# A change to a kernel

A Trainium2 kernel in raw Bass. Each change is traced through the code before it is run; then its result is given, and at the end why.

## The inputs

From the reference program:

~~~python
kernel_name = 'mk_audio_tower_d1_tok_audfeat1024_r4_a05583'
~~~

The reference program's inputs, by name, type and shape:

~~~text
x: float32 [64, 125, 128]
L0_tok_W: float32 [256, 256]
L0_tok_b: float32 [256]
L0_tok_gamma: float32 [256]
L0_tok_beta: float32 [256]
L0_attn_Wq: float32 [256, 256]
L0_attn_Wk: float32 [256, 256]
L0_attn_Wv: float32 [256, 256]
L0_attn_Wo: float32 [256, 256]
L0_ffn_router_w: float32 [256, 4]
L0_ffn_router_b: float32 [4]
L0_ffn_w1: float32 [4, 256, 1024]
L0_ffn_w3: float32 [4, 256, 1024]
L0_ffn_w2: float32 [4, 1024, 256]
~~~

## The kernel

This version passes the check below. Parts that the changes do not touch are left out, as marked.

~~~python
from contextlib import ExitStack
import concourse.bass as bass
from concourse import mybir
F32 = mybir.dt.float32
F32R = mybir.dt.float32r
I32 = mybir.dt.int32
U32 = mybir.dt.uint32
ALU = mybir.AluOpType
ACT = mybir.ActivationFunctionType
AX = mybir.AxisListType
CLIPS, SEQ, HEADS, HD = 64, 64, 16, 16
DM = HEADS * HD
TOKENS = CLIPS * SEQ
TILE = 128
PAIRS = TOKENS // (2 * TILE)
EXPERTS, FF = 4, 1024
KC = DM // 128
R = 32
VW = HD + 1
BLOCK = 512
REGION = TOKENS + BLOCK
BLOCKS = (2 * TOKENS + EXPERTS * (BLOCK - 1)) // BLOCK
ROW = 264
# ... lines 24 to 59 left out
def wait(eng, sem, value):
    if not isinstance(value, int) or value > 0:
        eng.wait_ge(sem, value)
def wait_apart(eng, passed, sem, value):
    wait(eng, sem, value)
    eng.sem_inc(passed, 1)
# ... lines 66 to 76 left out
class Shared:
    def __init__(self, nc, ctx):
        def sb(name, shape, dt=F32):
            return ctx.enter_context(nc.sbuf_tensor(name, shape, dt))
# ... lines 81 to 85 left out
        self.scat_hi = ctx.enter_context(nc.semaphore("scat_hi"))
        self.scat_lo = ctx.enter_context(nc.semaphore("scat_lo"))
# ... lines 88 to 100 left out
def attention_phase(nc, patches, w_tok, vecs, w_qkv, w_o, w_r, consts, w13, w2, out, rows, shared):
    with ExitStack() as ctx:
        def sb(name, shape, dt=F32):
            return ctx.enter_context(nc.sbuf_tensor(name, shape, dt))
        def sem(name):
            return ctx.enter_context(nc.semaphore(name))
        K = sb("K", [128, NCONST])
        wtok = sb("wtok", [128, KC, DM])
# ... lines 109 to 117 left out
        def k(name):
            return K[:, C[name][0]:C[name][1]]
        pt = sb("pt", [128, 2, KC, 128])
# ... lines 121 to 123 left out
        mv1 = sb("mv1", [128, 2, 2])
        sd1 = sb("sd1", [128, 2])
        rs1 = sb("rs1", [128, 2])
        st2 = sb("st2", [128, 2, 6])
        mv2 = sb("mv2", [128, 2, 2])
        sd2 = sb("sd2", [128, 2])
        rs2 = sb("rs2", [128, 2])
        h = [sb(f"h{s}", [128, 2, DM]) for s in range(2)]
        held = [sb(f"held{s}", [128, 2, DM]) for s in range(2)]
        hn = sb("hn", [128, 2, DM])
        hnTh = sb("hnTh", [128, 2, KC, 128], F32R)
        hnTl = sb("hnTl", [128, 2, KC, 128], F32R)
# ... lines 136 to 141 left out
        tk = sb("tk", [128, 2, 8, 128])
# ... lines 143 to 151 left out
        prob = sb("prob", [128, 2, 1024])
        rden = sb("rden", [128, 2, 2, 4, 2])
        an = sb("an", [128, 2, 2, 8, HD])
        ath = sb("ath", [128, 2, 2, 2, 64], F32R)
        atl = sb("atl", [128, 2, 2, 2, 64], F32R)
        x2 = sb("x2", [128, 2, DM])
        st3 = sb("st3", [128, 2, 6])
        mv3 = sb("mv3", [128, 2, 2])
        sd3 = sb("sd3", [128, 2])
        rs3 = sb("rs3", [128, 2])
        xrow = [sb(f"xrow{s}", [128, 2, ROW]) for s in range(2)]
# ... lines 163 to 189 left out
        ihi = sb("ihi", [128, 2, 1], U32)
        ilo = sb("ilo", [128, 2, 1], U32)
# ... lines 192 to 205 left out
        PS = ctx.enter_context(nc.psum_tensor("PS", [128, 8, 512], F32))
        M0, M1, M2, M3, P0, D0, D1, P1 = (PS[:, n, :] for n in range(8))
        DB, PB = (D0, D1), (P0, P1)
        def at_bank(u):
            return P1[:, u * 256:(u + 1) * 256].rearrange("p (c g q) -> p c g q", c=2, g=2)
# ... lines 211 to 218 left out
        S = {n: sem(n) for n in names}
# ... lines 220 to 222 left out
        def _(sp):
# ... lines 224 to 230 left out
            def write_padding():
# ... lines 232 to 237 left out
                                     pad[:, 0:tiles, :]).then_inc(S["pad_out"], 16)
                sp.dma_start(rows[EXPERTS * REGION:EXPERTS * REGION + BLOCK, :].rearrange("(s p) n -> p s n", p=128),
                             pad[:, :, :]).then_inc(S["pad_out"], 16)
            def step(i, par, embed, front, att, back, route):
                if isinstance(i, int) and i == PAIRS:
                    write_padding()
                if embed and not (isinstance(i, int) and i < -1):
                    wait(sp, S["e_done"], i + 2)
                    sp.dma_start(pt[:, :, :, :], patches[i + 2]).then_inc(S["pt_in"], 16)
                if att:
                    wait(sp, S["h_ready"], i + 1)
                    wait(sp, S["x2_ready"], i - 1)
                    sp.dma_start(held[par][:, :, :], h[par][:, :, :]).then_inc(S[f"held_in{par}"], 16)
                if back:
                    wait(sp, S["x2_ready"], i)
                    sp.dma_start(out[bass.ds((i - 1) * 256, 256), :].rearrange("(u p) n -> p u n", p=128),
                                 x2[:, :, :]).then_inc(S["out_stored"], 16)
# ... lines 255 to 259 left out
            sp.wait_ge(S["out_stored"], 16 * PAIRS)
        @block.tensor
        def _(pe):
            pe.wait_ge(S["embed_in"], 16 * 3)
            def distances(a, u):
                if u == 1:
                    wait(pe, S["dist_ready"], 4 * a + 2)
                for j in range(8):
                    mm = pe.matmul(DB[j // 4][:, (j % 4) * 128:(j % 4 + 1) * 128], tk[:, u, j, :],
                                   tq[:, u, j, :, :].rearrange("p g q -> p (g q)"), start=True, stop=True)
                mm.then_inc(S["d_done"], 1)
            def densities(a, u, g):
                if u == 1:
                    wait(pe, S["den_ready"], 4 * a + 2)
                wait(pe, S["ybd_ready"], 4 * a + 4 - 2 * g)
                own = slice(g * 8, g * 8 + 8)
# ... lines 276 to 281 stand in the diff
                wait(pe, S["sq_ready"], 2 * f + u + 1)
                wait(pe, S["v_ready"], 4 * f + 2 * u + 2)
                for m in range(8):
                    mm = pe.transpose(PS[:, 2 * u + m // 4, (m % 4) * 128:(m % 4 + 1) * 128],
                                      aug[:, u, 1, 2 * m:2 * m + 2, :, :].rearrange("p a b c -> p (a b c)"),
                                      k("ident"))
                mm.then_inc(S["tk_done"], 1)
                if att:
                    wait(pe, S["dist_ready"], 4 * a + 3 + u)
                for m in range(8):
                    mm = pe.matmul(DB[u][:, m * 64:(m + 1) * 64],
                                   aug[:, u, 0, 2 * m:2 * m + 2, :, :].rearrange("p a b c -> p (a b c)"),
                                   k("fold"), start=True, stop=True)
                mm.then_inc(S["tq_done"], 1)
            def project(f, u):
                for bank, n0, n1, done in ((2 * u, 0, 2 * DM, "qk_done"), (2 * u + 1, 2 * DM, 3 * DM, "v_done")):
                    for t, (x, w) in enumerate(((hnTh, wqkvh), (hnTh, wqkvl), (hnTl, wqkvh))):
                        if t == 2 and u == 0 and bank == 0:
                            wait(pe, S["hnTl_ready"], f + 1)
                        for c in range(KC):
                            mm = pe.matmul(PS[:, bank, 0:n1 - n0], x[:, u, c, :], w[:, c, n0:n1],
                                           start=(t == 0 and c == 0), stop=(t == 2 and c == KC - 1))
# ... lines 304 to 327 stand in the diff
                    wait(pe, S["xs_ready"], i + 1 if att else PAIRS)
                    wait(pe, S["yl_ready"], i + 1 if att else PAIRS)
# ... lines 330 to 366 stand in the diff
                                              an[:, u, c, :, :].rearrange("p a b -> p (a b)"), k("ident"))
                    mm.then_inc(S["at_done"], 1)
                if att:
                    distances(a, 1)
                    densities(a, 1, 0)
                if back:
                    wait(pe, S["at_ready"], 2 * i)
# ... lines 374 to 382 stand in the diff
                if front:
                    transpose_factors(f, a, 0, att)
# ... lines 385 to 390 stand in the diff
                        wait(pe, S["den_ready"], 4 * a + 4)
                    for u in range(2):
                        for c in range(KC):
                            mm = pe.transpose(P1[:, (2 * u + c) * 128:(2 * u + c + 1) * 128],
                                              xrow[1 - par][:, u, c * 128:(c + 1) * 128], k("ident"))
                    mm.then_inc(S["xnt_done"], 1)
                    wait(pe, S["xnT_ready"], i)
                    for u in range(2):
                        for c in range(KC):
                            mm = pe.matmul(P1[:, u * 4:u * 4 + 4], xnT[:, u, c, :], wr[:, c, :],
                                           start=(c == 0), stop=(c == KC - 1))
# ... lines 402 to 407 stand in the diff
                                     k("ident"))
                    for u in range(2):
                        mm = pe.matmul(P0[:, 256:320], yb[:, u, :, :, :, :].rearrange("p s a b c -> p (s a b c)"),
                                       k("fold"), start=(u == 0), stop=(u == 1))
                    mm.then_inc(S["xy_done"], 1)
                if back:
# ... lines 414 to 416 left out
                    pe.matmul(P1[:, 16:24], k("tri"), msk, start=True, stop=True)
                    pe.matmul(P1[:, 24:32], k("ones"), msk, start=True, stop=True).then_inc(S["px_done"], 1)
            walk(pe, step)
        @block.vector
        def _(dve):
# ... lines 422 to 439 left out
            def stats(src, st, mv, p, n1, n2, ready, upto):
                dve.wait_ge(ready, upto)
                for u in range(2):
                    last = dve.bn_stats(st[:, u, :], src(u)).then_inc(S[n1], 1)
                wait_apart(dve, S["passed_dve"], S[n1], 2 * p + 2)
                for u in range(2):
                    last = dve.bn_aggr(mv[:, u, :], st[:, u, :]).then_inc(S[n2], 1)
            def inverse(sd, rs, p, n1, n2):
                dve.wait_ge(S[n1], p + 1)
                dve.reciprocal(rs[:, :], sd[:, :]).then_inc(S[n2], 1)
                dve.wait_ge(S[n2], p + 1)
            def densities(a, u):
                for n, half in enumerate((u == 0, u == 1)):
                    half = int(half)
                    dve.wait_ge(S["p_done"], 4 * a + 2 * u + n + 1)
                    if n == 0:
                        wait(dve, S["w_ready"], 2 * a - 1 + u)
                    dve.tensor_scalar(den[:, u, half * 512:(half + 1) * 512], PB[half][:, :], 1e-6, None,
                                      ALU.max).then_inc(S["den_ready"], 1)
            def add_density(a, u):
                dve.wait_ge(S["dist_ready"], 4 * a + 2 * u + 2)
                dve.wait_ge(S["den_ready"], 4 * a + 2 * u + 2)
                dve.tensor_tensor(dsum[:, u, :], dist[:, u, :], den[:, u, :], ALU.add).then_inc(S["dsum_ready"], 1)
            def probabilities(a, u):
                dve.wait_ge(S["e_ready"], 2 * a + u + 1)
                if u == 0:
                    wait(dve, S["av_done"], 2 * a)
                dve.tensor_tensor(prob[:, u, :], dist[:, u, :], den[:, u, :], ALU.mult).then_inc(S["w_ready"], 1)
            def normalise(b, u):
                dve.wait_ge(S["av_done"], 2 * b + u + 1)
                for g in range(2):
                    own = slice(64 * g, 64 * g + 64)
                    den_ps = PS[own, 1 + 2 * u:3 + 2 * u, 0:16 * VW].rearrange(
                        "p k (j c d e) -> p k j c d e", j=4, c=2, d=2)[:, :, :, :, g, HD]
                    dve.reciprocal(rden[own, u, :, :, :], den_ps).then_inc(S["rden_ready"], 1)
                if u == 0:
                    wait(dve, S["at_done"], b)
                for g in range(2):
                    own = slice(64 * g, 64 * g + 64)
                    dve.wait_ge(S["rden_ready"], 4 * b + 2 * u + g + 1)
                    for q in range(2):
                        o_ps = PS[own, 1 + 2 * u + q, 0:16 * VW].rearrange(
                            "p (j c d e) -> p j c d e", j=4, c=2, d=2)[:, :, :, g, 0:HD]
                        dst = an[own, u, :, 4 * q:4 * q + 4, :].rearrange("p c j e -> p j c e")
                        dve.tensor_tensor(dst, o_ps, rden[own, u, q, :, :].unsqueeze(3).to_broadcast([64, 4, 2, HD]),
                                          ALU.mult).then_inc(S["an_ready"], 1)
            def project_out(f, u, par):
                dve.wait_ge(S["v_done"], 2 * f + u + 1)
                for c in range(2):
                    own = slice(64 * c, 64 * c + 64)
                    dve.tensor_copy(v[1 - par][own, u, :, c, :, 0:HD],
                                    PS[own, 2 * u + 1, 0:DM].rearrange("p (j g e) -> p j g e", j=8, g=2))\
                       .then_inc(S["v_ready"], 1)
                dve.wait_ge(S["sq_ready"], 2 * f + u + 1)
                if u == 0:
                    wait(dve, S["xy_done"], f)
                dve.tensor_reduce(nrm[:, u, :, :].rearrange("p a b -> p (a b)"),
                                  sq[:, u, :].rearrange("p (a e) -> p a e", e=HD), AX.X, ALU.add)\
                   .then_inc(S["nrm_ready"], 1)
                dve.wait_ge(S["nrm_ready"], 2 * f + u + 1)
                dve.tensor_scalar(nrm[:, u, 0, :], nrm[:, u, 0, :], 0.25, None, ALU.mult).then_inc(S["nq_ready"], 1)
                dve.wait_ge(S["nq_ready"], 2 * f + u + 1)
                nq = nrm[:, u, 0, :].unsqueeze(2).to_broadcast([128, HEADS, 2])
                nk = nrm[:, u, 1, :].unsqueeze(2).to_broadcast([128, HEADS, 2])
                clip = k("clip").unsqueeze(1).to_broadcast([128, HEADS, 2])
                neg = k("negclip").unsqueeze(1).to_broadcast([128, HEADS, 2])
                dve.tensor_tensor(aug[:, u, 0, :, :, HD], nq, clip, ALU.mult).then_inc(S["aug_ready"], 1)
                dve.tensor_tensor(aug[:, u, 1, :, :, HD + 1], nk, clip, ALU.mult).then_inc(S["aug_ready"], 1)
                for copy in range(2):
                    dve.scalar_tensor_tensor(out=xb[:, u, copy, u, :, :].rearrange("p c h -> p h c"), in0=nk,
                                             scalar=1.0, in1=neg, op0=ALU.subtract, op1=ALU.mult)\
                       .then_inc(S["aug_ready"], 1)
                    dve.scalar_tensor_tensor(out=yb[:, u, copy, u, :, :].rearrange("p c h -> p h c"), in0=nq,
                                             scalar=1.0, in1=neg, op0=ALU.subtract, op1=ALU.mult)\
                       .then_inc(S["aug_ready"], 1)
            def gates(c, par):
                g0 = 5 * c
                dve.wait_ge(S["ex_ready"], c + 1)
                dve.tensor_tensor(mg[:, :, :], ex[:, :, :], mask[par][:, :, :], ALU.mult).then_inc(S["gate_step"], 1)
                dve.wait_ge(S["gate_step"], g0 + 1)
                dve.tensor_reduce(s2[:, :], mg[:, :, :], AX.X, ALU.add).then_inc(S["gate_step"], 1)
                dve.wait_ge(S["gate_step"], g0 + 2)
                dve.reciprocal(r2[:, :], s2[:, :]).then_inc(S["gate_step"], 1)
                dve.wait_ge(S["gate_step"], g0 + 3)
                dve.tensor_tensor(xrow[par][:, :, DM:DM + 4], mg[:, :, :],
                                  r2[:, :].unsqueeze(2).to_broadcast([128, 2, 4]), ALU.mult).then_inc(S["gate_step"], 1)
                dve.tensor_copy(xrow[par][:, :, DM + 4:DM + 5], tokno[:, :].unsqueeze(2)).then_inc(S["gate_step"], 1)
                dve.wait_ge(S["gate_step"], g0 + 5)
                dve.tensor_scalar(tokno[:, :], tokno[:, :], 256.0, None, ALU.add).then_inc(S["tok_step"], 1)
# ... lines 529 to 538 stand in the diff
                    dve.wait_ge(S["const_in"], 16 * 4)
                    dve.tensor_scalar(wqkv[:, :, 0:DM], wqkv[:, :, 0:DM], -2.0, None, ALU.mult).then_inc(S["init_ready"], 1)
                    dve.wait_ge(S["init_ready"], 6)
                    dve.tensor_copy(wqkvh[:, :, :], wqkv[:, :, :]).then_inc(S["init_ready"], 1)
                    dve.tensor_copy(woh[:, :, :], wo[:, :, :]).then_inc(S["init_ready"], 1)
                    dve.wait_ge(S["init_ready"], 8)
                    dve.tensor_tensor(wqkvl[:, :, :], wqkv[:, :, :], wqkvh[:, :, :].bitcast(F32), ALU.subtract)\
                       .then_inc(S["init_ready"], 1)
# ... lines 547 to 598 stand in the diff
                                      rbias[:, :].unsqueeze(1).to_broadcast([128, 2, 4]), ALU.add).then_inc(S["lg_ready"], 1)
                    dve.wait_ge(S["lg_ready"], i)
                    g0 = 4 * b
# ... lines 602 to 609 left out
                    dve.tensor_tensor(gt[:, :, :, :].rearrange("p u i j -> p u (i j)"),
                                      gt[:, :, :, :].rearrange("p u i j -> p u (i j)"),
                                      k("after").unsqueeze(1).to_broadcast([128, 2, 16]), ALU.mult).then_inc(S["gt_ready"], 1)
                    dve.tensor_tensor(ge[:, :, :, :].rearrange("p u i j -> p u (i j)"),
                                      ge[:, :, :, :].rearrange("p u i j -> p u (i j)"),
                                      k("before").unsqueeze(1).to_broadcast([128, 2, 16]), ALU.mult).then_inc(S["ge_ready"], 1)
                    dve.wait_ge(S["gt_ready"], 4 * b + 3)
                    dve.wait_ge(S["ge_ready"], 4 * b + 3)
                    dve.tensor_tensor(gt[:, :, :, :], gt[:, :, :, :], ge[:, :, :, :], ALU.add).then_inc(S["gt_ready"], 1)
                    dve.wait_ge(S["rk_ready"], 2 * b + 1)
                    wait(dve, S["ex_ready"], b)
                    dve.tensor_tensor(lm[:, :, :], lg[:, :, :], m1[:, :, :].to_broadcast([128, 2, 4]), ALU.subtract)\
                       .then_inc(S["lm_ready"], 1)
                    dve.wait_ge(S["gt_ready"], 4 * b + 4)
                    dve.tensor_reduce(rk[:, :, :].rearrange("p u e -> p (u e)"),
                                      gt[:, :, :, :].rearrange("p u i j -> p (u i) j"), AX.X, ALU.add)\
                       .then_inc(S["rk_ready"], 1)
                    dve.wait_ge(S["rk_ready"], 2 * b + 2)
                    wait(dve, S["slot_ready"], 2 * (i - 2))
                    dve.tensor_scalar(mask[1 - par][:, :, :], rk[:, :, :], 1.5, None, ALU.is_lt).then_inc(S["mask_ready"], 1)
# ... lines 630 to 648 stand in the diff
                       .then_inc(S["tkb_ready"], 1)
                    dve.wait_ge(S["xy_done"], f + 1)
                    if att:
                        dve.wait_ge(S["p_done"], 4 * a + 4)
                    xT = P0[:, 0:256].rearrange("p (u n) -> p u n", u=2)
                    yT = P0[:, 256:320]
# ... lines 655 to 657 left out
                    dve.wait_ge(S["xs_hi"], f + 1)
                    dve.tensor_tensor(xs[64:128, :, :], xT[64:128], xs[64:128, :, :].bitcast(F32), ALU.subtract)\
                       .then_inc(S["xs_ready"], 1)
# ... lines 661 to 666 stand in the diff
            def link(ins):
                n[0] += 1
                ins.then_inc(S["tab_step"], 1)
                dve.wait_ge(S["tab_step"], n[0])
            dve.wait_ge(S["slot_step"], 14 * (PAIRS - 1) + 4)
            link(dve.tensor_tensor(cnt[:, :], base[:, :], k("region"), ALU.subtract))
            link(dve.tensor_tensor(cmpb[:, :, :], cnt[:, :].unsqueeze(2).to_broadcast([128, 4, 9]),
                                   k("steps").unsqueeze(1).to_broadcast([128, 4, 9]), ALU.is_gt))
            link(dve.tensor_reduce(nb[:, :], cmpb[:, :, :], AX.X, ALU.add))
            link(dve.tensor_copy(cum[:, 0:1], nb[:, 0:1]))
            for e in range(1, 4):
                link(dve.tensor_tensor(cum[:, e:e + 1], cum[:, e - 1:e], nb[:, e:e + 1], ALU.add))
# ... lines 679 to 700 left out
        def _(act):
            act.wait_ge(S["embed_in"], 16 * 3)
            act.wait_ge(S["zero_ready"], 5)
            def deviation(mv, sd, p, eps, n1, n2, used):
                act.wait_ge(S[n1], 2 * p + 2)
                wait(act, S[used], p)
                act.activation(sd[:, :], mv[:, :, 1], ACT.Sqrt, bias=k(eps)).then_inc(S[n2], 1)
            def distances(a, u):
                act.wait_ge(S["d_done"], 2 * a + u + 1)
                for half in range(2):
                    if half == 0:
                        wait(act, S["w_ready"], 2 * a - 1 + u)
                    act.activation(dist[:, u, half * 512:(half + 1) * 512], DB[half][:, :], ACT.Relu)\
                       .then_inc(S["dist_ready"], 1)
# ... lines 715 to 718 left out
            def split(f, u):
                act.wait_ge(S["qk_done"], 2 * f + u + 1)
                wait(act, S["nrm_ready"], 2 * f + u - 1 if u else 2 * f)
                act.activation(sq[:, u, :], PS[:, 2 * u, :], ACT.Square).then_inc(S["sq_ready"], 1)
# ... lines 723 to 729 left out
            def weights(a, u):
                act.wait_ge(S["c_ready"], 2 * a + u + 1)
                act.activation(dist[:, u, :], dist[:, u, :], ACT.Ln).then_inc(S["ln_ready"], 1)
                act.wait_ge(S["ln_ready"], 2 * a + u + 1)
                act.activation(dist[:, u, :], dist[:, u, :], ACT.Exp, scale=-2.0).then_inc(S["e_ready"], 1)
            def factors(f, a, u, att):
                act.wait_ge(S["tk_done"], 2 * f + u + 1)
                if att and u == 0:
                    act.wait_ge(S["d_done"], 2 * a + 2)
                act.activation(tk[:, u, 0:4, :].rearrange("p a b -> p (a b)"), PS[:, 2 * u, :], ACT.Copy)\
                   .then_inc(S["tka_ready"], 1)
                act.wait_ge(S["tq_done"], 2 * f + u + 1)
                for g in range(2):
                    own = slice(64 * g, 64 * g + 64)
                    act.activation(tq[own, u, :, g, :], DB[u][own, :].rearrange("p (m q) -> p m q", m=8),
                                   ACT.Copy).then_inc(S["tq_ready"], 1)
# ... lines 746 to 759 stand in the diff
                if back:
                    act.wait_ge(S["at_done"], i)
                    wait(act, S["wo_done"], b)
                    for u in range(2):
                        act.activation(ath[:, u, :, :, :].rearrange("p g c q -> p c g q"), at_bank(u), ACT.Copy)\
                           .then_inc(S["at_ready"], 1)
                if att:
                    distances(a, 1)
                if back:
                    deviation(mv3, sd3, b, "eps_ln", "mv3_ready", "sd3_ready", "rs3_ready")
                if front:
                    split(f, 1)
                if back:
                    act.wait_ge(S["xnt_done"], i)
                    wait(act, S["lg_done"], b)
                    act.activation(xnT[:, :, :, :].rearrange("p a b c -> p (a b c)"), P1[:, :], ACT.Copy)\
                       .then_inc(S["xnT_ready"], 1)
# ... lines 777 to 790 stand in the diff
                    wait(act, S["gate_step"], 5 * b)
                    act.activation(ex[:, :, :], lm[:, :, :], ACT.Exp).then_inc(S["ex_ready"], 1)
                    act.wait_ge(S["px_done"], i)
# ... lines 794 to 799 stand in the diff
            pool.wait_ge(S["embed_in"], 16 * 3)
            pool.memset(pad[:, :, :], 0.0).then_inc(S["padzero_ready"], 1)
            for s in range(2):
                pool.memset(xrow[s][:, :, DM + 4:ROW], 0.0).then_inc(S["padzero_ready"], 1)
            pool.wait_ge(S["padzero_ready"], 3)
            pool.tensor_copy(pad[:, :, DM + 4:DM + 5], k("dump").unsqueeze(2)).then_inc(S["pad_ready"], 1)
            def add_roots(a, u):
                pool.wait_ge(S["ra_ready"], 2 * a + u + 1)
                pool.wait_ge(S["rb_ready"], 2 * a + u + 1)
                pool.tensor_tensor(dist[:, u, :], dist[:, u, :], dsum[:, u, :], ALU.add).then_inc(S["c_ready"], 1)
            def step(i, par, embed, front, att, back, route):
                g, f, a, b = i + 2, i + 1, i, i - 1
                if route:
                    c = i - 2
                    s0 = 14 * c
                    pool.wait_ge(S["px_ready"], c + 1)
# ... lines 816 to 827 left out
                    link(6, pool.tensor_tensor(t2[:, :, 0:1], mask[par][:, :, 0:1], mask[par][:, :, 1:2], ALU.add))
                    link(7, pool.tensor_tensor(t2[:, :, 1:2], t2[:, :, 0:1], mask[par][:, :, 2:3], ALU.add))
                    link(8, pool.tensor_tensor(t3[:, :, 0:1], slot[:, :, 1:2], mask[par][:, :, 0:1], ALU.mult))
                    link(9, pool.tensor_tensor(t3[:, :, 1:3], slot[:, :, 2:4], t2[:, :, :], ALU.mult))
                    link(10, pool.tensor_tensor(hi[:, :, :], t3[:, :, 0:1], t3[:, :, 1:2], ALU.add))
                    link(11, pool.tensor_tensor(hi[:, :, :], hi[:, :, :], t3[:, :, 2:3], ALU.add))
                    link(12, pool.tensor_tensor(t2[:, :, :], slot[:, :, 0:2], slot[:, :, 2:4], ALU.add))
                    link(13, pool.tensor_tensor(tot[:, :, :], t2[:, :, 0:1], t2[:, :, 1:2], ALU.add))
                    link(14, pool.tensor_tensor(lo[:, :, :], tot[:, :, :], hi[:, :, :], ALU.subtract))
                    wait(pool, S["scat_hi"], 32 * c)
                    wait_apart(pool, S["passed_pool"], S["scat_lo"], 32 * c)
                    pool.tensor_copy(ihi[:, :, :], hi[:, :, :]).then_inc(S["slot_ready"], 1)
                    pool.tensor_copy(ilo[:, :, :], lo[:, :, :]).then_inc(S["slot_ready"], 1)
# ... lines 841 to 846 stand in the diff
                        .then_inc(S["yg_ready"], 1)
                    pool.wait_ge(S["yg_ready"], g + 1)
                    wait(pool, S["hn_ready"], 2 * (g - 1))
                    if att:
# ... lines 851 to 866 stand in the diff
                        head = K[:, C["head"][0] + g * 8:C["head"][0] + g * 8 + 8].unsqueeze(2).to_broadcast([128, 8, 64])
                        for part, dst, ready in ((yh, ybdh, "yh_ready"), (yl, ybdl, "yl_ready")):
                            pool.wait_ge(S[ready], f + 1)
                            if att:
                                pool.wait_ge(S["p_done"], 4 * a + 4)
                            pool.tensor_tensor(dst[:, own, :], part[:, :].bitcast(F32).unsqueeze(1).to_broadcast([128, 8, 64]),
                                               head, ALU.mult).then_inc(S["ybd_ready"], 1)
            walk(pool, step)
def mixture_phase(nc, rows, w13, w2, consts, out, shared):
    with ExitStack() as ctx:
        def sb(name, shape, dt=F32):
            return ctx.enter_context(nc.sbuf_tensor(name, shape, dt))
        def sem(name):
            return ctx.enter_context(nc.semaphore(name))
        ident = sb("identb", [128, 128])
# ... lines 882 to 898 left out
        PS = ctx.enter_context(nc.psum_tensor("PB", [128, 8, 512], F32))
        names = """ident_in gsel_ready gsum_ready gate_ready tok_ready t_done xh_ready xl_ready wah_ready wal_ready wbh_ready
            wbl_ready h1_done h3_done act1_ready hid_ready hh_ready hl_ready o_done oy_act oy_dve added passed_pool""".split()
        S = {n: sem(n) for n in names}
# ... lines 903 to 960 left out
        def _(pe):
            pe.wait_ge(S["ident_in"], 16)
            def transpose_x(i):
# ... lines 964 to 966 left out
                for c in range(KC):
                    for r in range(4):
                        mm = pe.transpose(PS[:, T + c, r * 128:(r + 1) * 128], xg[:, r, c * 128:(c + 1) * 128],
                                          ident[:, :])
                mm.then_inc(S["t_done"], 1)
            def hidden(i, par, c):
# ... lines 973 to 977 left out
                for w, (bank, used, done) in enumerate(((H1, "act1_ready", "h1_done"), (H3, "hid_ready", "h3_done"))):
                    wait(pe, S[used], n - 1)
                    for m in range(KC):
                        for t, (a, b) in enumerate(((wah, xh[par]), (wah, xl[par]), (wal, xh[par]))):
                            mm = pe.matmul(PS[:, bank + c % 2, :], a[:, c, w, m, :], b[:, m, :],
                                           start=(m == 0 and t == 0), stop=(m == KC - 1 and t == 2))
                    mm.then_inc(S[done], 1)
            def output(i, c):
# ... lines 986 to 993 left out
                for r in range(4):
                    for t, (a, b) in enumerate(((hh, wbh), (hh, wbl), (hl, wbh))):
                        mm = pe.matmul(PS[:, O + r // 2, (r % 2) * DM:(r % 2 + 1) * DM],
# ... lines 997 to 1145 left out
def program(nc, patches, w_tok, vecs, w_qkv, w_o, w_r, w13, w2, consts, out):
    rows = nc.dram_tensor("rows", [EXPERTS * REGION + BLOCK, ROW], F32).ap()
# ... lines 1148 to 1187 left out
~~~

## The check

Each version is built for the chip and then run in the instruction-level simulator with its race detector on. The run must end, and the outputs must be finite and agree with the reference within bounds. A version can fail by a data race, a semaphore race, a deadlock, NaN or inf, wrong values, a read of memory that it has not written, or a refusal by the build. The simulator fills memory that was never written with NaN and refuses most reads of bytes that still belong to an earlier tile. The race detector takes semaphore waits and drains, with what follows from them, as order. Queue order serves between TensorE's matmuls and transposes, except in the row-tile case below; on another engine it does not order a compute instruction's write after an earlier compute instruction's read, whatever the distance. It also counts as data races, when nothing orders them, two engines on one PSUM bank and 32-partition quadrant, reads included; two matmuls from different row tiles of one tiling mode into one bank and quadrant; and two Pool instructions in which different Q7 cores both read or both write the same 16 partitions, the cores being counted from each operand's start partition. A wait on an engine's compute instruction covers its earlier compute instructions. Most reads of SBUF or PSUM bytes last written under another tensor's name are refused, padding included.

## Change 1, to the kernel above

~~~diff
--- before.py
+++ after.py
@@ -276,6 +276,15 @@
                 pe.matmul(PB[g][:, :], xs[:, u, :], ybdh[:, own, :].rearrange("p h q -> p (h q)"), start=True, stop=False)
                 pe.matmul(PB[g][:, :], xs[:, u, :], ybdl[:, own, :].rearrange("p h q -> p (h q)"), start=False, stop=True)\
                   .then_inc(S["p_done"], 1)
+            def attend(b, s, u):
+                wait(pe, S["v_ready"], 4 * (b + 1))
+                wait(pe, S["w_ready"], 2 * b + u + 1)
+                for j in range(8):
+                    bank = PS[:, 1 + 2 * u + j // 4, (j % 4) * 4 * VW:(j % 4 + 1) * 4 * VW]
+                    mm = pe.matmul(bank, prob[:, u, j * 128:(j + 1) * 128],
+                                   v[s][:, u, j, :, :, :].rearrange("p a b c -> p (a b c)"),
+                                   start=True, stop=True)
+                mm.then_inc(S["av_done"], 1)
             def transpose_factors(f, a, u, att):
                 wait(pe, S["aug_ready"], 6 * (2 * f + u + 1))
                 wait(pe, S["data_ready"], 2 * (2 * f + u + 1))
@@ -304,24 +313,6 @@
                     mm.then_inc(S[done], 1)
             def step(i, par, embed, front, att, back, route):
                 g, f, a, b = i + 2, i + 1, i, i - 1
-                if embed:
-                    wait(pe, S["pt_in"], 16 * (g + 1))
-                    wait(pe, S["y_ready"], g)
-                    wait(pe, S["tka_ready"], 2 * f - 1)
-                    for u in range(2):
-                        for c in range(KC):
-                            mm = pe.matmul(M0[:, u * DM:(u + 1) * DM], pt[:, u, c, :], wtok[:, c, :],
-                                           start=(c == 0), stop=(c == KC - 1))
-                    mm.then_inc(S["e_done"], 1)
-                if front:
-                    wait(pe, S["hn_ready"], 2 * f + 2)
-                    wait(pe, S["px_ready"], i - 1)
-                    wait(pe, S["den_ready"], 4 * i)
-                    for u in range(2):
-                        for c in range(KC):
-                            mm = pe.transpose(P1[:, (2 * u + c) * 128:(2 * u + c + 1) * 128],
-                                              hn[:, u, c * 128:(c + 1) * 128], k("ident"))
-                    mm.then_inc(S["ht_done"], 1)
                 if att or back:
                     wait(pe, S["tka_ready"], 2 * (i + 1) if att else 2 * PAIRS)
                     wait(pe, S["tkb_ready"], 2 * (i + 1) if att else 2 * PAIRS)
@@ -330,37 +321,39 @@
                 if att:
                     wait(pe, S["tq_ready"], 4 * a + 4)
                     distances(a, 0)
-                    if front:
-                        wait(pe, S["hnTl_ready"], f + 1)
-                    else:
-                        wait(pe, S["px_ready"], i - 1)
+                    wait(pe, S["px_ready"], i - 1)
                     densities(a, 0, 1)
                     densities(a, 0, 0)
                 if back:
-                    wait(pe, S["v_ready"], 4 * i)
-                    for u in range(2):
-                        wait(pe, S["w_ready"], 2 * b + u + 1)
-                        if u == 1 and att:
-                            wait(pe, S["den_ready"], 4 * a + 2)
-                        for j in range(8):
-                            bank = PS[:, 1 + 2 * u + j // 4, (j % 4) * 4 * VW:(j % 4 + 1) * 4 * VW]
-                            mm = pe.matmul(bank, prob[:, u, j * 128:(j + 1) * 128],
-                                           v[1 - par][:, u, j, :, :, :].rearrange("p a b c -> p (a b c)"),
-                                           start=True, stop=True)
-                        mm.then_inc(S["av_done"], 1)
+                    attend(b, 1 - par, 0)
+                if front:
+                    wait(pe, S["hn_ready"], 2 * f + 2)
+                    if att:
+                        wait(pe, S["den_ready"], 4 * a + 2)
+                    for u in range(2):
+                        for c in range(KC):
+                            mm = pe.transpose(P1[:, (2 * u + c) * 128:(2 * u + c + 1) * 128],
+                                              hn[:, u, c * 128:(c + 1) * 128], k("ident"))
+                    mm.then_inc(S["ht_done"], 1)
+                if back:
+                    if att:
+                        wait(pe, S["den_ready"], 4 * a + 2)
+                    attend(b, 1 - par, 1)
                 if front:
                     wait(pe, S["hnT_ready"], f + 1)
                     if isinstance(i, int) and i < 0:
                         pe.wait_ge(S["const_in"], 16 * 4)
                         pe.wait_ge(S["init_ready"], 10)
-                    if embed:
-                        wait(pe, S["y_ready"], g + 1)
                     if back:
                         wait(pe, S["an_ready"], 8 * b + 4)
                     project(f, 0)
                 if back:
                     wait(pe, S["an_ready"], 8 * i)
                     wait(pe, S["px_ready"], i - 1)
+                    if front:
+                        wait(pe, S["hnTl_ready"], f + 1)
+                    if att:
+                        wait(pe, S["den_ready"], 4 * a + 2)
                     for u in range(2):
                         for c in range(2):
                             mm = pe.transpose(P1[:, (2 * u + c) * 128:(2 * u + c + 1) * 128],
@@ -374,9 +367,9 @@
                     wait(pe, S["atl_ready"], 2 * i)
                     for u in range(2):
                         for t, (x, w) in enumerate(((ath, woh), (ath, wol), (atl, woh))):
-                            for g in range(2):
-                                mm = pe.matmul(M2[:, u * DM:(u + 1) * DM], x[:, u, g, :, :].rearrange("p c q -> p (c q)"),
-                                               w[:, g, :], start=(t == 0 and g == 0), stop=(t == 2 and g == 1))
+                            for half in range(2):
+                                mm = pe.matmul(M2[:, u * DM:(u + 1) * DM], x[:, u, half, :, :].rearrange("p c q -> p (c q)"),
+                                               w[:, half, :], start=(t == 0 and half == 0), stop=(t == 2 and half == 1))
                     mm.then_inc(S["wo_done"], 1)
                 if att:
                     densities(a, 1, 1)
@@ -385,6 +378,14 @@
                     if back:
                         wait(pe, S["x2_ready"], i)
                     project(f, 1)
+                if embed:
+                    wait(pe, S["pt_in"], 16 * (g + 1))
+                    wait(pe, S["den_ready"], 4 * f)
+                    for u in range(2):
+                        for c in range(KC):
+                            mm = pe.matmul(P0[:, u * DM:(u + 1) * DM], pt[:, u, c, :], wtok[:, c, :],
+                                           start=(c == 0), stop=(c == KC - 1))
+                    mm.then_inc(S["e_done"], 1)
                 if back:
                     wait(pe, S["xn_ready"], 2 * i)
                     if att:
@@ -402,6 +403,8 @@
                     mm.then_inc(S["lg_done"], 1)
                 if front:
                     transpose_factors(f, a, 1, att)
+                    if embed:
+                        wait(pe, S["y_ready"], g + 1)
                     wait_apart(pe, S["passed_pe"], S["den_ready"], 4 * a + 4 if att else 0)
                     for u in range(2):
                         pe.transpose(P0[:, u * 128:(u + 1) * 128], xb[:, u, :, :, :, :].rearrange("p s a b c -> p (s a b c)"),
@@ -529,10 +532,59 @@
                 dve.wait_ge(S["tok_step"], c + 1)
             def step(i, par, embed, front, att, back, route):
                 g, f, a, b = i + 2, i + 1, i, i - 1
+                if front:
+                    stats(lambda u: h[1 - par][:, u, :], st2, mv2, f, "st2_ready", "mv2_ready", S["h_ready"], f + 1)
+                if front:
+                    inverse(sd2, rs2, f, "sd2_ready", "rs2_ready")
+                    wait(dve, S["ht_done"], f)
+                    for u in range(2):
+                        dve.tensor_scalar(hn[:, u, :], h[1 - par][:, u, :], mv2[:, u, 0:1], rs2[:, u:u + 1],
+                                          ALU.subtract, ALU.mult).then_inc(S["hn_ready"], 1)
+                if att:
+                    densities(a, 0)
+                    add_density(a, 0)
+                if back:
+                    normalise(b, 0)
+                if front:
+                    dve.wait_ge(S["hnT_ready"], f + 1)
+                    dve.tensor_tensor(hnTl[:, :, :, :].rearrange("p a b c -> p (a b c)"), P1[:, :],
+                                      hnTh[:, :, :, :].rearrange("p a b c -> p (a b c)").bitcast(F32), ALU.subtract)\
+                       .then_inc(S["hnTl_ready"], 1)
+                if back:
+                    normalise(b, 1)
+                if route:
+                    gates(i - 2, par)
+                if back:
+                    for u in range(2):
+                        dve.wait_ge(S["at_ready"], 2 * b + 2)
+                        dve.tensor_tensor(atl[:, u, :, :, :].rearrange("p g c q -> p c g q"), at_bank(u),
+                                          ath[:, u, :, :, :].bitcast(F32).rearrange("p g c q -> p c g q"), ALU.subtract)\
+                           .then_inc(S["atl_ready"], 1)
+                if front:
+                    project_out(f, 0, par)
+                if back:
+                    dve.wait_ge(S["wo_done"], i)
+                    wait(dve, S["out_stored"], 16 * (i - 1))
+                    dve.wait_ge(S[f"held_in{1 - par}"], 8 * (b - 1 + par) + 16)
+                    dve.tensor_tensor(x2[:, :, :], M2[:, :].rearrange("p (u n) -> p u n", u=2), held[1 - par][:, :, :],
+                                      ALU.add).then_inc(S["x2_ready"], 1)
+                    stats(lambda u: x2[:, u, :], st3, mv3, b, "st3_ready", "mv3_ready", S["x2_ready"], i)
+                if back:
+                    inverse(sd3, rs3, b, "sd3_ready", "rs3_ready")
+                    wait(dve, S["scat_hi"], 32 * (i - 2))
+                    wait(dve, S["scat_lo"], 32 * (i - 2))
+                    for u in range(2):
+                        dve.tensor_scalar(xrow[1 - par][:, u, 0:DM], x2[:, u, :], mv3[:, u, 0:1], rs3[:, u:u + 1],
+                                          ALU.subtract, ALU.mult).then_inc(S["xn_ready"], 1)
+                if att:
+                    densities(a, 1)
+                    add_density(a, 1)
+                if front:
+                    project_out(f, 1, par)
                 if embed:
                     dve.wait_ge(S["e_done"], g + 1)
                     wait(dve, S["yg_ready"], g)
-                    dve.tensor_tensor(y[:, :, :], M0[:, :].rearrange("p (u n) -> p u n", u=2),
+                    dve.tensor_tensor(y[:, :, :], P0[:, :].rearrange("p (u n) -> p u n", u=2),
                                       vec[:, 0:1, :].to_broadcast([128, 2, DM]), ALU.add).then_inc(S["y_ready"], 1)
                     stats(lambda u: y[:, u, :], st1, mv1, g, "st1_ready", "mv1_ready", S["y_ready"], g + 1)
                 if isinstance(i, int) and i < -1:
@@ -547,52 +599,11 @@
                     dve.tensor_tensor(wol[:, :, :], wo[:, :, :], woh[:, :, :].bitcast(F32), ALU.subtract)\
                        .then_inc(S["init_ready"], 1)
                 if front:
-                    dve.wait_ge(S["hnT_ready"], f + 1)
-                    dve.tensor_tensor(hnTl[:, :, :, :].rearrange("p a b c -> p (a b c)"), P1[:, :],
-                                      hnTh[:, :, :, :].rearrange("p a b c -> p (a b c)").bitcast(F32), ALU.subtract)\
-                       .then_inc(S["hnTl_ready"], 1)
-                if att:
-                    densities(a, 0)
-                    add_density(a, 0)
-                if back:
-                    normalise(b, 0)
-                    normalise(b, 1)
-                if embed:
-                    inverse(sd1, rs1, g, "sd1_ready", "rs1_ready")
-                    for u in range(2):
-                        dve.tensor_scalar(y[:, u, :], y[:, u, :], mv1[:, u, 0:1], rs1[:, u:u + 1], ALU.subtract,
-                                          ALU.mult).then_inc(S["yn_ready"], 1)
-                if route:
-                    gates(i - 2, par)
-                if back:
-                    for u in range(2):
-                        dve.wait_ge(S["at_ready"], 2 * b + 2)
-                        dve.tensor_tensor(atl[:, u, :, :, :].rearrange("p g c q -> p c g q"), at_bank(u),
-                                          ath[:, u, :, :, :].bitcast(F32).rearrange("p g c q -> p c g q"), ALU.subtract)\
-                           .then_inc(S["atl_ready"], 1)
-                if front:
-                    project_out(f, 0, par)
-                if back:
-                    dve.wait_ge(S["wo_done"], i)
-                    wait(dve, S["out_stored"], 16 * (i - 1))
-                    dve.wait_ge(S[f"held_in{1 - par}"], 8 * (b - 1 + par) + 16)
-                    dve.tensor_tensor(x2[:, :, :], M2[:, :].rearrange("p (u n) -> p u n", u=2), held[1 - par][:, :, :],
-                                      ALU.add).then_inc(S["x2_ready"], 1)
-                    stats(lambda u: x2[:, u, :], st3, mv3, b, "st3_ready", "mv3_ready", S["x2_ready"], i)
-                if back:
-                    inverse(sd3, rs3, b, "sd3_ready", "rs3_ready")
-                    wait(dve, S["scat_hi"], 32 * (i - 2))
-                    wait(dve, S["scat_lo"], 32 * (i - 2))
-                    for u in range(2):
-                        dve.tensor_scalar(xrow[1 - par][:, u, 0:DM], x2[:, u, :], mv3[:, u, 0:1], rs3[:, u:u + 1],
-                                          ALU.subtract, ALU.mult).then_inc(S["xn_ready"], 1)
-                if att:
-                    densities(a, 1)
-                    add_density(a, 1)
-                if front:
-                    project_out(f, 1, par)
-                if embed:
-                    stats(lambda u: h[par][:, u, :], st2, mv2, g, "st2_ready", "mv2_ready", S["h_ready"], g + 1)
+                    dve.wait_ge(S["tk_done"], 2 * f + 1)
+                    if att:
+                        dve.wait_ge(S["d_done"], 2 * a + 2)
+                    dve.tensor_copy(tk[:, 0, 4:8, :], M1[:, :].rearrange("p (m n) -> p m n", m=4))\
+                       .then_inc(S["tkb_ready"], 1)
                 if back:
                     dve.wait_ge(S["lg_done"], i)
                     dve.tensor_tensor(lg[:, :, :], P1[:, 0:8].rearrange("p (u e) -> p u e", u=2),
@@ -630,19 +641,10 @@
                     dve.tensor_copy(ge[:, 0, 0, 0:1], k("one")).then_inc(S["ge_ready"], 1)
                     dve.wait_ge(S["ge_ready"], 4 * b + 4)
                 if embed:
-                    inverse(sd2, rs2, g, "sd2_ready", "rs2_ready")
-                    wait(dve, S["ht_done"], g)
-                    for u in range(2):
-                        dve.tensor_scalar(hn[:, u, :], h[par][:, u, :], mv2[:, u, 0:1], rs2[:, u:u + 1],
-                                          ALU.subtract, ALU.mult).then_inc(S["hn_ready"], 1)
-                if att:
-                    probabilities(a, 0)
-                if front:
-                    dve.wait_ge(S["tk_done"], 2 * f + 1)
-                    if att:
-                        dve.wait_ge(S["d_done"], 2 * a + 2)
-                    dve.tensor_copy(tk[:, 0, 4:8, :], M1[:, :].rearrange("p (m n) -> p m n", m=4))\
-                       .then_inc(S["tkb_ready"], 1)
+                    inverse(sd1, rs1, g, "sd1_ready", "rs1_ready")
+                    for u in range(2):
+                        dve.tensor_scalar(y[:, u, :], y[:, u, :], mv1[:, u, 0:1], rs1[:, u:u + 1], ALU.subtract,
+                                          ALU.mult).then_inc(S["yn_ready"], 1)
                 if front:
                     dve.wait_ge(S["tk_done"], 2 * f + 2)
                     dve.tensor_copy(tk[:, 1, 4:8, :], M3[:, :].rearrange("p (m n) -> p m n", m=4))\
@@ -661,6 +663,7 @@
                     dve.wait_ge(S["yh_ready"], f + 1)
                     dve.tensor_tensor(yl[:, :], yT, yh[:, :].bitcast(F32), ALU.subtract).then_inc(S["yl_ready"], 1)
                 if att:
+                    probabilities(a, 0)
                     probabilities(a, 1)
             walk(dve, step)
             n = [0]
@@ -746,14 +749,15 @@
             def step(i, par, embed, front, att, back, route):
                 g, f, a, b = i + 2, i + 1, i, i - 1
                 if front:
+                    deviation(mv2, sd2, f, "eps_ln", "mv2_ready", "sd2_ready", "rs2_ready")
+                if att:
+                    distances(a, 0)
+                if front:
                     act.wait_ge(S["ht_done"], f + 1)
                     wait(act, S["v_done"], 2 * f)
                     act.activation(hnTh[:, :, :, :].rearrange("p a b c -> p (a b c)"), P1[:, :], ACT.Copy)\
                        .then_inc(S["hnT_ready"], 1)
-                if embed:
-                    deviation(mv1, sd1, g, "eps_tok", "mv1_ready", "sd1_ready", "rs1_ready")
-                if att:
-                    distances(a, 0)
+                if att:
                     roots(a, 0)
                 if front:
                     split(f, 0)
@@ -777,14 +781,10 @@
                 if att:
                     roots(a, 1)
                 if embed:
-                    deviation(mv2, sd2, g, "eps_ln", "mv2_ready", "sd2_ready", "rs2_ready")
+                    deviation(mv1, sd1, g, "eps_tok", "mv1_ready", "sd1_ready", "rs1_ready")
                 act.preload_act_table_set("natural_log_exp_and_others")
                 if front:
                     factors(f, a, 0, att)
-                if att:
-                    weights(a, 0)
-                    weights(a, 1)
-                if front:
                     factors(f, a, 1, att)
                 if back:
                     act.wait_ge(S["lm_ready"], i)
@@ -794,6 +794,9 @@
                     wait(act, S["slot_ready"], 2 * b)
                     act.activation(px[:, :, :, :].rearrange("p a b c -> p (a b c)"), P1[:, 16:32], ACT.Copy)\
                        .then_inc(S["px_ready"], 1)
+                if att:
+                    weights(a, 0)
+                    weights(a, 1)
             walk(act, step)
         @block.gpsimd
         def _(pool):
@@ -841,6 +844,16 @@
                     pool.wait_ge(S["slot_ready"], 2 * c + 2)
                 if att:
                     add_roots(a, 0)
+                if route:
+                    if isinstance(c, int) and c == PAIRS - 1:
+                        pool.wait_ge(S["pad_out"], 16 * (2 * EXPERTS + 1))
+                    wait_apart(pool, S["passed_pool"], S["gate_step"], 5 * c + 5)
+                    for u in range(2):
+                        for ix, done in ((ihi, "scat_hi"), (ilo, "scat_lo")):
+                            pool.indirect_dma_start(rows[:, :], bass.IndirectOffsetOnAxis(ap=ix[:, u, :], axis=0),
+                                                    xrow[par][:, u, :], None).then_inc(S[done], 16)
+                if att:
+                    add_roots(a, 1)
                 if embed:
                     pool.wait_ge(S["yn_ready"], 2 * g + 2)
                     pool.tensor_tensor(yg[:, :, :], y[:, :, :], vec[:, 1:2, :].to_broadcast([128, 2, DM]), ALU.mult)\
@@ -851,16 +864,6 @@
                         wait(pool, S[f"held_in{par}"], 8 * (a - par) + 16)
                     pool.tensor_tensor(h[par][:, :, :], yg[:, :, :], vec[:, 2:3, :].to_broadcast([128, 2, DM]),
                                        ALU.add).then_inc(S["h_ready"], 1)
-                if route:
-                    if isinstance(c, int) and c == PAIRS - 1:
-                        pool.wait_ge(S["pad_out"], 16 * (2 * EXPERTS + 1))
-                    wait_apart(pool, S["passed_pool"], S["gate_step"], 5 * c + 5)
-                    for u in range(2):
-                        for ix, done in ((ihi, "scat_hi"), (ilo, "scat_lo")):
-                            pool.indirect_dma_start(rows[:, :], bass.IndirectOffsetOnAxis(ap=ix[:, u, :], axis=0),
-                                                    xrow[par][:, u, :], None).then_inc(S[done], 16)
-                if att:
-                    add_roots(a, 1)
                 if front:
                     for g in (1, 0):
                         own = slice(g * 8, g * 8 + 8)
~~~

### Trace

1. Hunks in order.
 - PE gains `attend(b, s, u)`: `prob`, `v`, banks 1–2 (u=0) or 3–4 (u=1), `av_done`.
 - PE loses the early embed matmul (M0) and the early `hn` transposes (P1).
 - PE: the `px_ready` wait becomes unconditional under att. attend 0, `hn` transposes into P1, then attend 1. The P1 waits before the `an` transposes grow.
 - PE: the `g` loop in the output projection becomes `half`.
 - PE: embed matmul goes into P0 after `project(f, 1)`. A `y_ready` wait comes before the `xb` transposes.
 - DVE: stats, inverse and `hn` move one step later, to index f on `h[1 - par]`. `hnTl` sits between the two normalise calls. y comes from P0. `tk` u=0 copy moves earlier, y normalisation and `probabilities(a, 0)` later.
 - ACT: deviation of mv2 to the step start, mv1 after roots, weights to the end.
 - Pool: scatter and `add_roots(a, 1)` ahead of the embed part.

2. Name scope. Is `g` still i+2 where the new PE embed uses it? The old `for g in range(2)` in step would have left 1. The diff renames it `half`, and `distances`, `densities` and `project` have their own scopes. In Pool, `for g in (1, 0)` comes after the embed part. Closed by `for half in range(2)`.

3. P0 under embed. Bank 4 has these users in one step: densities half 0, attend u=1 (`1 + 2 * u + j // 4` = 4), the embed matmul, and the xb/yb group.
 - i=-2, g=0: `den_ready` 4f=-4, skipped; the bank is unused.
 - i=-1, g=1: `den_ready` 0, skipped. DVE read P0 for y(0) in the previous step. PE has already passed `hn_ready` 2, which DVE increments after y(0), so the read is covered.
 - i=0, g=2: the step start waited `xs_ready` 1 and `yl_ready` 1, which cover the xT and yT reads of f=0; y(1) was awaited at i=-1 by `y_ready` 2. Then `den_ready` 4 covers both density reads of a=0.
 - Middle i: `an_ready` 8i precedes, so normalise(b, 1) has left bank 4, and `den_ready` 4a+4 covers the densities.
 After embed, the next writer is the xb transpose, behind `wait(pe, S["y_ready"], g + 1)`. At i=PAIRS-2 embed is off and `den_ready` 4a+4 remains. All P0 accesses are ordered.

4. attend u=1 on bank 4. densities(a, 0, 0) wrote it, and DVE reads it for den_ready 4a+2. Both the front branch and `if att: wait den_ready 4*a+2` precede attend 1. At i=PAIRS att is off; the previous step had waited `den_ready` 4a+4 before its xn transposes. Closed.

5. P1 for the moved hn transposes. Earlier use in the step: densities(a, 0, 1). DVE takes half 1 first for u=0, so `den_ready` 4a+1 is P1; the wait is 4a+2. Before that stands the px read by ACT, and `px_ready` i-1 is waited before the densities: 0 at i=1, 1 at i=2. Then ACT hnTh reads P1, DVE hnTl after `hnT_ready`. The next P1 write is the `an` transposes, behind the new `hnTl_ready` f+1. At i=0 without back, `project(f, 0)` waits `hnTl_ready` before densities(0, 1, 1). No bank overlap is left.

6. Banks 0–3. Bank 0 no longer carries embed, so dropping `y_ready` before project is consistent. project(f, 0) writes 0 and 1: `tka_ready`/`tkb_ready` 2(i+1) at the step start, and `an_ready` 8b+4 for normalise(b, 0), which gives four increments per u. Bank 2 also takes wo and then project(f, 1), behind `x2_ready` i. Bank 3 is behind `an_ready` 8i.

7. The v buffer: project_out(f) writes `v[1 - par]`, and attend(b) reads the same buffer, since f=b+2. project_out waits `v_done` 2f+1, whose matmul follows both attends in PE order. The Trainium skill says MATMULs complete in program order, so the read is over.

8. h and hn parity. Pool writes h(g) into `h[par]`; at the next step that is `h[1 - par]`, index f. DVE waits `h_ready` f+1. Overwrite of `h[par]` waits `hn_ready` 2(g-1)=2f, i.e. hn(a), done in step i-1, and `held_in`. At i=0 that is 2, supplied at i=-1. Correct data.

9. Same-engine write-after-read on DVE: can `inverse(sd2, rs2, f)` overwrite `rs2` while hn(f-1) reads it? The `hn_ready` wait in the pool chain covers only hn(f-2). But in step i-1 DVE waited `hnT_ready` f for hnTl, and that rests on `ht_done`, which rests on `hn_ready` 2f. So hn(f-1) is complete. `mv2` goes the same way; `hn` itself waits `ht_done` f. For y: rs1 and mv1 readers reach `yn_ready`, Pool yg, `h_ready`, waited at the next step's stats.

10. den, dist, prob. densities(a, 0) waits `w_ready` 2a-1, u=1 waits 2a: the products of step a-1, both at the end of that step's DVE list. `probabilities(a, 0)` waits `av_done` 2a, both attends of b=a-1. attend in the next step waits `w_ready` 2b+u+1. Consistent.

11. Moved tk copy: `tk_done` 2f+1 and `d_done` 2a+2 travel with it, and the order of `tkb_ready` increments (u=0, u=1) stays.

12. Deadlock, one middle step. DVE: stats needs Pool's h of the last step. ACT: mv2 deviation, then distances(a, 0) from PE. DVE hn, densities; PE attend 0, hn transposes, attend 1; ACT hnTh; DVE normalise 0, hnTl, normalise 1; PE project(f, 0), an transposes; ACT split, ath; DVE atl; PE wo; DVE x2; PE project(f, 1), embed; DVE project_out(f, 1), y. ACT xnT waits `xnt_done`, which PE reaches after embed, whose `den_ready` 4f comes from DVE densities(a, 1) before y. ACT mv1 deviation comes after roots; DVE inverse(sd1) follows lg, and lg needs xnT, earlier on ACT. ACT then factors, ex, px, weights: px needs `slot_ready` 2b, Pool's first part of this step. weights needs add_roots, which Pool runs before its embed wait on `yn_ready`. No cycle is found.

13. Pool scatter, earlier: `slot_ready` 2c+2 and `gate_step` 5c+5 travel with it; gates(i-2) needs `ex_ready` i-1 from the preceding step. ACT ex waits `gate_step` 5b, given by this step's gates.

14. The body of `walk`, roots and the px preface are left out; nothing printed contradicts them. Operands are legal: DVE reads P0 as its one PSUM input, and PE alone writes it. No size grows.

15. Forecast: a pass. The riskiest new access is the embed matmul into P0, closed by `wait(pe, S["den_ready"], 4 * f)` with `y_ready` g+1 afterwards and `xs_ready`/`yl_ready` at the step start. The remaining doubt is an ordering hidden in left-out lines.

Verdict before the run: it passes the check (chance of passing: 83 in 100).

### Result

The version passed the check.

## Why change 1 passed

A near version failed with a data race:

~~~text
RaceCondition: Single-core race (core 0)
READ(pt) without proper synchronization with prior op WRITE(pt) that updates pt_in to 64, but this READ only waited on pt_in >= 48. The prior op is SDMA packets on HWDGE queue of SP (qSPDynamicHW) engines 0,1,2,3,4,5,6,7,8,9,10,11,12,13,14,15 (#11 on engine 0).
Prior Instruction I-67 :  SP DMACopy wait:S[e_done]>=3 out=[dt.float32@pt_set:[[512, 128], [1, 512]]] in=[dt.float32@in_patches_set+196608:[[512, 128], [1, 512]]] queue=qSPDynamicHW mode=Copy oob_is_err=True cce_op=AluOpType.bypass single_packet=False ant_dge_precooked=True  update:S[pt_in]+=16
[cut]
~~~

From that version to this one:

~~~diff
--- before.py
+++ after.py
@@ -368,7 +368,7 @@
                     for u in range(2):
                         for t, (x, w) in enumerate(((ath, woh), (ath, wol), (atl, woh))):
-                            for g in range(2):
-                                mm = pe.matmul(M2[:, u * DM:(u + 1) * DM], x[:, u, g, :, :].rearrange("p c q -> p (c q)"),
-                                               w[:, g, :], start=(t == 0 and g == 0), stop=(t == 2 and g == 1))
+                            for half in range(2):
+                                mm = pe.matmul(M2[:, u * DM:(u + 1) * DM], x[:, u, half, :, :].rearrange("p c q -> p (c q)"),
+                                               w[:, half, :], start=(t == 0 and half == 0), stop=(t == 2 and half == 1))
                     mm.then_inc(S["wo_done"], 1)
                 if att:
~~~

The place where it could most easily have broken is the new PE embed block, which now stands after the output projection in `step` and still uses `g` as `i + 2`. The line that keeps it right is `for half in range(2)`. Python gives `step` one local `g`. In the near version `for g in range(2)` left it at 1 before `wait(pe, S["pt_in"], 16 * (g + 1))`.

That fits the message. At i=1, where `back` (b=0) first applies, the matmul on `pt` needs load g=3, so `pt_in` 64. With g=1 the code asks for 32. PE had already waited for 48 at i=0 (g=2), so the detector reports 48. The unordered writer, I-67, waits `e_done` 3, which is `i + 2` at i=1. The only lines that differ are those of this loop.

The rule comes from the code and the message: the awaited count must cover the load being read. The same stale `g` would have reduced `wait(pe, S["y_ready"], g + 1)` from 4 to 2 at i=1; the printed part of the message does not show its effect. In the kernel before the change the old loop was harmless, because embed had used `g` earlier in `step`. The new P0 use holds by `wait(pe, S["den_ready"], 4 * f)` and the later `y_ready` wait.

On a chip. No chip run of this version is shown, and a pass in the simulator leaves that open.

The trace in hindsight. The forecast was right. Step 2 decided it: it saw that the old loop "would have left 1" and closed the question with the renamed loop. It did not carry this on to `pt_in` 32 against 64; the message shows the 64 and the earlier wait for 48, and the 32 follows from the code. The counts recomputed from the printed lines agree: `den_ready` 4 at i=0, `an_ready` 8b+4, `hn_ready` 2f, `av_done` 2a, `gate_step` 5b. Step 13 is wrong in one detail: the `slot_ready` 2c+2 wait does not travel with the scatter; it stays where it was, before `add_roots(a, 0)`, and still precedes the scatter, while `gate_step` 5c+5 moves with it. Steps 12 and 14 rest partly on left-out lines, the bodies of `walk`, `roots` and the part before px; the pass settles those doubts for the simulator only.

To carry over. When a block is moved later inside a Python function that emits instructions, check that no loop between its old and new place rebinds a name its wait counts use; here a loop over `g` lowered the `pt_in` count.
